# A change to a kernel

A Trainium2 kernel in Tile for eight cores. Each change is traced through the code before it is run; then its result is given, and at the end why.

## The inputs

From the reference program:

~~~python
kernel_name = 'mk_conv_attn_hybrid_d2_conv_nchw512_r2_f0da52'
~~~

The reference program's inputs, by name, type and shape, before any split over the cores:

~~~text
x: bfloat16 [16, 256, 32, 32]
L0_conv_norm_w: bfloat16 [256]
L0_conv_norm_b: bfloat16 [256]
L0_conv_qkv_w: bfloat16 [768, 256]
L0_conv_qkv_b: bfloat16 [768]
L0_conv_proj_w: bfloat16 [256, 256]
L0_conv_proj_b: bfloat16 [256]
L1_ffn_weight: bfloat16 [256, 256]
L1_ffn_bias: bfloat16 [256]
~~~

## The kernel

This version passes the check below.

~~~python
import concourse.bass as bass
import concourse.tile as tile
from concourse import mybir
from concourse.libnrt import PhysicalAddress, get_dma_mask_from_physical, logical_to_physical_core_id
from concourse.masks import make_identity
F32 = mybir.dt.float32
BF16 = mybir.dt.bfloat16
AF = mybir.ActivationFunctionType
OP = mybir.AluOpType
AX = mybir.AxisListType
ET = mybir.EngineType
N_IMG = 2
T = 1024
NT = 8
CHUNKS = [[(6, 2), (4, 2), (2, 2), (0, 2)], [(6, 2), (4, 2), (2, 2), (0, 2)]]
CHUNK_OF = [{i: c for c, (i0, n) in enumerate(ch) for i in range(i0, i0 + n)} for ch in CHUNKS]
LAST = (1, 3)
PARTS = [[[((0, 1), c)] for c in range(4)], [[((0, 1), 4)], [((0, 1), 5)], [((0, 1), 6)], [((0,), 7), ((1,), 8)]]]
VW = 260
HB = 2
REC_MIN, REC_MAX = 1e-15, 1e10
def input_shard_spec():
    return {"x": (("core_a", "core_b", "hbm"), None, None, None)}
def kernel(tc, ins, outs):
    nc = tc.nc
    x = ins["x"]
    out = outs[0].rearrange("(r b) (h p) y z -> b h p r (y z)", p=128, b=N_IMG)
    groups = [list(range(8))]
    with (
        tc.sbuf_pool(name="const", bufs=1) as cp,
        tc.sbuf_pool(name="img", bufs=2) as ip,
        tc.sbuf_pool(name="work", bufs=2) as wp,
        tc.sbuf_pool(name="small", bufs=6) as sp,
        tc.psum_pool(name="ps_s", bufs=2) as ps_s,
        tc.psum_pool(name="ps_a", bufs=2) as ps_a,
        tc.psum_pool(name="ps_m", bufs=2) as ps_m,
    ):
        nc.scalar.preload_act_table_set("natural_log_exp_and_others")
        X = [ip.tile([128, 2, T], BF16, name="X") for _ in range(N_IMG)]
        def load_x(b, h, eng):
            eng.dma_start(out=X[b][:, h, :], in_=x[b].rearrange("(h p) y z -> h p (y z)", p=128)[h])
        load_x(0, 0, nc.sync)
        load_x(0, 1, nc.scalar)
        wqkv = cp.tile([128, 6, 256], BF16, name="wqkv")
        nc.sync.dma_start(out=wqkv[:], in_=ins["L0_conv_qkv_w"].rearrange("(k p) c -> p k c", p=128))
        vrow = cp.tile([12, 128], BF16, name="vrow")
        nc.sync.dma_start(out=vrow[0:2, :], in_=ins["L0_conv_norm_w"].rearrange("(k p) -> k p", p=128))
        nc.sync.dma_start(out=vrow[2:4, :], in_=ins["L0_conv_norm_b"].rearrange("(k p) -> k p", p=128))
        nc.sync.dma_start(out=vrow[4:10, :], in_=ins["L0_conv_qkv_b"].rearrange("(k p) -> k p", p=128))
        nc.sync.dma_start(out=vrow[10:12, :], in_=ins["L1_ffn_bias"].rearrange("(k p) -> k p", p=128))
        wproj = cp.tile([128, 2, 256], BF16, name="wproj")
        nc.sync.dma_start(out=wproj[:], in_=ins["L0_conv_proj_w"].rearrange("(k p) c -> p k c", p=128))
        bp_row = cp.tile([1, 256], BF16, name="bp_row")
        nc.sync.dma_start(out=bp_row[:], in_=ins["L0_conv_proj_b"].rearrange("(o c) -> o c", o=1))
        load_x(1, 0, nc.sync)
        load_x(1, 1, nc.sync)
        wffn = cp.tile([128, 2, 256], BF16, name="wffn")
        nc.sync.dma_start(out=wffn[:], in_=ins["L1_ffn_weight"].rearrange("(k p) c -> p k c", p=128))
        wt = wp.tile([128, T], BF16, name="sq")
        nc.vector.memset(wt[:, 0:512], 0.0)
        ident = cp.tile([128, 128], BF16, name="ident")
        make_identity(nc, ident[:])
        gmat = cp.tile([128, 128], F32, name="gmat")
        nc.gpsimd.memset(gmat[:], 0.0)
        for g in range(4):
            nc.gpsimd.memset(gmat[32 * g:32 * g + 32, 32 * g:32 * g + 32], 1.0 / 32768)
        onesm = cp.tile([128, 128], F32, name="onesm")
        nc.gpsimd.memset(onesm[:], 1.0 / 65536)
        ones_bf = cp.tile([128, 128], BF16, name="ones_bf")
        nc.gpsimd.memset(ones_bf[:], 1.0)
        ones_f = cp.tile([128, 1], F32, name="ones_f")
        nc.gpsimd.memset(ones_f[:], 1.0)
        eps5 = cp.tile([128, 1], F32, name="eps5")
        nc.gpsimd.memset(eps5[:], 1e-5)
        neg1 = cp.tile([128, 1], F32, name="neg1")
        nc.gpsimd.memset(neg1[:], -1.0)
        V, TN = [], []
        for b in range(N_IMG):
            V.append([cp.tile([128, VW], BF16, name=f"V{b}{j}") for j in range(NT)])
            TN.append([cp.tile([128, VW], BF16, name=f"TN{b}{j}") for j in range(NT)])
            for j in range(NT):
                nc.gpsimd.memset(V[b][j][:, 256:257], 1.0)
                nc.gpsimd.memset(TN[b][j][:, 256:257], 1.0)
        OB = [[cp.tile([128, 2, n * 128], BF16, name=f"ob{b}{c}") for c, (_, n) in enumerate(CHUNKS[b])]
              for b in range(N_IMG)]
        flags = cp.tile([1, 2], mybir.dt.int32, name="flags")
        stage = [[cp.tile([128, 7, 2 * n * 128], BF16, name=f"stage{b}{c}") for c, (_, n) in enumerate(CHUNKS[b])]
                 for b in range(N_IMG)]
        stages = [t[:] for row in stage for t in row]
        def load_vecs():
            pv = ps_m.tile([128, 12], BF16, name="m")
            nc.tensor.transpose(pv[:], vrow[:], ident[0:12, 0:12])
            vf = cp.tile([128, 12], F32, name="vf")
            nc.vector.tensor_copy(out=vf[:], in_=pv[:])
            vecs = cp.tile([128, 12], BF16, name="vecs")
            nc.vector.tensor_copy(out=vecs[:], in_=pv[:])
            return vf, vecs
        A = cp.tile([128, 2, 256], BF16, name="A")
        wpT = cp.tile([128, 2, 256], BF16, name="wpT")
        wvp = cp.tile([128, 2, 256], BF16, name="wvp")
        kb = cp.tile([128, 2], F32, name="kb")
        bvb = cp.tile([128, 2, 128], BF16, name="bvb")
        def weights_qk():
            pm = ps_m.tile([128, 2, 256], F32, name="m")
            for hc in range(2):
                for k in range(2):
                    nc.tensor.matmul(pm[:, hc, :], lhsT=wqkv[:, k, hc * 128:hc * 128 + 128],
                                     rhs=wqkv[:, 2 + k, :], start=k == 0, stop=k == 1)
            nc.scalar.activation(A[:], pm[:], AF.Copy)
        def weights_kb():
            pk = ps_m.tile([128, 2], F32, name="m")
            for hc in range(2):
                for k in range(2):
                    nc.tensor.matmul(pk[:, hc:hc + 1], lhsT=wqkv[:, 2 + k, hc * 128:hc * 128 + 128],
                                     rhs=vecs[:, 4 + k:5 + k], start=k == 0, stop=k == 1)
            nc.vector.tensor_copy(out=kb[:], in_=pk[:])
        def weights_pt():
            pt = ps_m.tile([128, 2, 256], BF16, name="m")
            for a in range(2):
                for k in range(2):
                    nc.tensor.transpose(pt[:, k, a * 128:a * 128 + 128],
                                        wproj[:, a, k * 128:k * 128 + 128], ident[:])
            nc.scalar.activation(wpT[:], pt[:], AF.Copy)
        def weights_vp():
            pm = ps_m.tile([128, 2, 256], F32, name="m")
            for hc in range(2):
                for k in range(2):
                    nc.tensor.matmul(pm[:, hc, :], lhsT=wqkv[:, 4 + k, hc * 128:hc * 128 + 128],
                                     rhs=wpT[:, k, :], start=k == 0, stop=k == 1)
            nc.scalar.activation(wvp[:], pm[:], AF.Copy)
            for k in range(2):
                nc.vector.tensor_scalar(bvb[:, k, :], ones_bf[:], vf[:, 8 + k:9 + k], None, OP.mult)
        def warm(n):
            pw = ps_s.tile([128, T], F32, name="s")
            for _ in range(n):
                nc.tensor.matmul(pw[:, 0:512], lhsT=wt[:, 0:128], rhs=wt[:, 0:512], start=True, stop=True)
        tot = cp.tile([128, 2], F32, name="tot")
        def weights_ffn_sums():
            junk = wp.tile([128, T], BF16, name="sq")
            w = wffn[:].rearrange("p k c -> p (k c)")
            nc.scalar.activation(junk[:, 0:512], w, AF.Copy, accum_out=tot[:, 0:1])
            nc.scalar.activation(junk[:, 0:512], w, AF.Abs, accum_out=tot[:, 1:2])
        def weights_ffn():
            pm = ps_m.tile([128, 2], F32, name="m")
            nc.tensor.matmul(pm[:], lhsT=onesm[:], rhs=tot[:], start=True, stop=True)
            mg = cp.tile([128, 2], F32, name="mg")
            nc.vector.tensor_copy(out=mg[:], in_=pm[:])
            gt = wp.tile([128, 2, 256], BF16, name="z")
            lt = wp.tile([128, 2, 256], BF16, name="z")
            sg = cp.tile([128, 2, 256], BF16, name="sg")
            nc.gpsimd.tensor_scalar(gt[:], wffn[:], mg[:, 0:1], 0.0, OP.subtract, OP.is_gt)
            nc.gpsimd.tensor_scalar(lt[:], wffn[:], mg[:, 0:1], 0.0, OP.subtract, OP.is_lt)
            nc.gpsimd.tensor_tensor(sg[:], gt[:], lt[:], OP.subtract)
            g7 = cp.tile([128, 1], F32, name="g7")
            nc.vector.tensor_scalar(g7[:], mg[:, 1:2], 7.0, None, OP.mult)
            qb = cp.tile([128, 2], F32, name="qb")
            nc.vector.tensor_scalar(qb[:], vf[:, 10:12], 7.0, 192.0, OP.mult, OP.add)
            return sg, g7, qb
        def gn_sums(b, split):
            me = sp.tile([128, 2, 2], F32, name="gme")
            if split:
                junk = wp.tile([128, T], BF16, name="sq")
                nc.scalar.activation(junk[:], X[b][:, 1, :], AF.Copy, accum_out=me[:, 0, 1:2])
                nc.scalar.activation(junk[:], X[b][:, 1, :], AF.Square, accum_out=me[:, 1, 1:2])
            return me
        def gn_half(b, me, h):
            st = sp.tile([128, 2, 6], F32, name="gst")
            for n in range(2):
                nc.vector.bn_stats(out=st[:, n, :], in_=X[b][:, h, n * 512:n * 512 + 512])
            mv = sp.tile([128, 2], F32, name="gmv")
            nc.vector.bn_aggr(out=mv[:], in_=st[:])
            nc.vector.tensor_scalar(me[:, 0, h:h + 1], mv[:, 0:1], 1024.0, None, OP.mult)
            sq = sp.tile([128, 1], F32, name="gsq")
            nc.vector.scalar_tensor_tensor(sq[:], mv[:, 0:1], mv[:, 0:1], mv[:, 1:2], OP.mult, OP.add)
            nc.vector.tensor_scalar(me[:, 1, h:h + 1], sq[:], 1024.0, None, OP.mult)
        def gn_coef(im, me):
            nw, nb = vf[:, 0:2], vf[:, 2:4]
            pg = ps_m.tile([128, 4], F32, name="m")
            nc.tensor.matmul(pg[:], lhsT=gmat[:], rhs=me[:].rearrange("p a h -> p (a h)"), start=True, stop=True)
            msq = sp.tile([128, 2], F32, name="gmsq")
            nc.scalar.activation(msq[:], pg[:, 0:2], AF.Square)
            va = sp.tile([128, 2], F32, name="gva")
            nc.vector.scalar_tensor_tensor(va[:], msq[:], -1.0, pg[:, 2:4], OP.mult, OP.add)
            nc.vector.tensor_scalar(va[:], va[:], 0.0, 1e-5, OP.max, OP.add)
            rs = sp.tile([128, 2], F32, name="grs")
            nc.scalar.activation(rs[:], va[:], AF.Ln)
            nc.scalar.activation(rs[:], rs[:], AF.Exp, scale=-0.5)
            im.As = ip.tile([128, 2, 256], BF16, name="As")
            for h in range(2):
                nc.vector.tensor_scalar(im.As[:, h, :], A[:, h, :], rs[:, h:h + 1], nw[:, h:h + 1], OP.mult, OP.mult)
            s = ip.tile([128, 2], F32, name="gs")
            nc.vector.tensor_tensor(s[:], rs[:], nw, OP.mult)
            t = ip.tile([128, 2], F32, name="gt_")
            nc.vector.tensor_tensor(t[:], pg[:, 0:2], s[:], OP.mult)
            nc.vector.tensor_tensor(t[:], nb, t[:], OP.subtract)
            im.s, im.t = s, t
        def transpose_x(im, j):
            pt = ps_a.tile([128, 2, 256], BF16, name="a")
            for q in range(2):
                for h in range(2):
                    nc.tensor.transpose(pt[:, q, h * 128:h * 128 + 128],
                                        X[im.b][:, h, (j + q) * 128:(j + q) * 128 + 128], ident[:])
            nc.scalar.activation(im.t1[:, j:j + 2, :], pt[:], AF.Copy)
        class Image:
            pass
        def attn1_init(im):
            s, t = im.s, im.t
            im.Wv = ip.tile([128, 2, 256], BF16, name="Wv")
            tb = ip.tile([128, 2], BF16, name="gtb")
            im.gb = ip.tile([128, 2], F32, name="gb")
            nc.vector.tensor_copy(out=tb[:], in_=t[:])
            pk = ps_m.tile([128, 2], F32, name="m")
            for hc in range(2):
                for k in range(2):
                    nc.tensor.matmul(pk[:, hc:hc + 1], lhsT=A[:, k, hc * 128:hc * 128 + 128],
                                     rhs=tb[:, k:k + 1], start=k == 0, stop=k == 1)
            nc.vector.tensor_tensor(im.gb[:], pk[:], kb[:], OP.add)
            nc.vector.tensor_tensor(im.gb[:], im.gb[:], s[:], OP.mult)
            im.Gs = ip.tile([128, 2, T], BF16, name="Gs")
            im.rec = ip.tile([128, NT], F32, name="rec1")
            im.t1 = ip.tile([128, NT, 256], F32, name="t1")
            im.mv = ip.tile([128, NT, 2], F32, name="mv1")
            im.uT = ip.tile([128, 2, T], BF16, name="uT")
            im.E1, im.E2, im.lt, im.dg = [], {}, {}, {}
        def attn1_g(im, init=None):
            tiles = []
            for n in range(2):
                pg = ps_s.tile([128, 2, 512], F32, name="s")
                for hc in range(2):
                    for k in range(2):
                        nc.tensor.matmul(pg[:, hc, :], lhsT=im.As[:, k, hc * 128:hc * 128 + 128],
                                         rhs=X[im.b][:, k, n * 512:n * 512 + 512], start=k == 0, stop=k == 1)
                if n == 0:
                    attn1_init(im)
                for hc in range(2):
                    o, sc, bi = im.Gs[:, hc, n * 512:n * 512 + 512], im.s[:, hc:hc + 1], im.gb[:, hc:hc + 1]
                    if hc == 0:
                        nc.scalar.activation(o, pg[:, hc, :], AF.Identity, bias=bi, scale=sc)
                    else:
                        nc.vector.tensor_scalar(o, pg[:, hc, :], sc, bi, OP.mult, OP.add)
        def attn1_const(im):
            t = im.t
            for h in range(2):
                nc.vector.tensor_scalar(im.Wv[:, h, :], wvp[:, h, :], im.s[:, h:h + 1], None, OP.mult)
            tbb = ip.tile([128, 2, 128], BF16, name="tbb")
            for k in range(2):
                nc.vector.tensor_scalar(tbb[:, k, :], ones_bf[:], t[:, k:k + 1], None, OP.mult)
            pc = ps_m.tile([128, 256], F32, name="m")
            for k in range(2):
                nc.tensor.matmul(pc[:], lhsT=tbb[:, k, :], rhs=wvp[:, k, :], start=k == 0, stop=False)
            for k in range(2):
                nc.tensor.matmul(pc[:], lhsT=bvb[:, k, :], rhs=wpT[:, k, :], start=False, stop=False)
            nc.tensor.matmul(pc[:], lhsT=ones_bf[0:1, :], rhs=bp_row[:], start=False, stop=True)
            im.crow = ip.tile([128, 256], F32, name="crow")
            nc.vector.tensor_copy(out=im.crow[:], in_=pc[:])
        def attn1_s(im, j):
            b = im.b
            ps = ps_s.tile([128, T], F32, name="s")
            order = [(k, n) for n in range(2) for k in range(2)] if j == 0 else [(k, n) for k in range(2) for n in range(2)]
            for k, n in order:
                nc.tensor.matmul(ps[:, n * 512:n * 512 + 512], lhsT=X[b][:, k, j * 128:j * 128 + 128],
                                 rhs=im.Gs[:, k, n * 512:n * 512 + 512], start=k == 0, stop=k == 1)
            e = ip.tile([128, T], BF16, name=f"E{j}")
            nc.scalar.activation(e[:], ps[:], AF.Exp, scale=1.0 / 16)
            im.E1.append(e)
        def attn1_v(im, j):
            b = im.b
            pv = ps_a.tile([128, 512], F32, name="a")
            for k in range(2):
                nc.tensor.matmul(pv[:, 0:256], lhsT=X[b][:, k, j * 128:j * 128 + 128], rhs=im.Wv[:, k, :],
                                 start=k == 0, stop=k == 1)
            nc.vector.tensor_tensor(V[b][j][:, 0:256], pv[:, 0:256], im.crow[:], OP.add)
        def attn1_av(im, i, lhs=None):
            b = im.b
            pa = ps_a.tile([128, 512], F32, name="a")
            for j in range(NT):
                l = im.E1[j][:, i * 128:i * 128 + 128] if lhs is None else lhs[:, j * 128:j * 128 + 128]
                nc.tensor.matmul(pa[:, 0:257], lhsT=l, rhs=V[b][j][:, 0:257], start=j == 0, stop=j == NT - 1)
            nc.vector.reciprocal(im.rec[:, i:i + 1], pa[:, 256:257])
            nc.vector.scalar_tensor_tensor(im.t1[:, i, :], pa[:, 0:256], im.rec[:, i:i + 1], im.t1[:, i, :],
                                           OP.mult, OP.add)
            bs = sp.tile([128, 6], F32, name="bs")
            nc.vector.bn_stats(out=bs[:], in_=im.t1[:, i, :])
            nc.vector.bn_aggr(out=im.mv[:, i, :], in_=bs[:])
            if i % HB == HB - 1:
                ln1_vec(im, i - HB + 1)
        def attn1_check(im):
            lo = sp.tile([128, NT], F32, name="lo")
            okm = sp.tile([128, 1], F32, name="okm")
            nc.vector.tensor_scalar(lo[:], im.rec[:], REC_MIN, None, OP.is_ge)
            nc.vector.scalar_tensor_tensor(lo[:], im.rec[:], REC_MAX, lo[:], OP.is_le, OP.mult)
            nc.vector.tensor_reduce(out=okm[:], in_=lo[:], axis=AX.X, op=OP.min)
            pf = ps_m.tile([1, 1], F32, name="m")
            nc.tensor.matmul(pf[:], lhsT=okm[:], rhs=ones_f[:], start=True, stop=True)
            nc.vector.tensor_copy(out=flags[:, im.b:im.b + 1], in_=pf[:])
        def attn1_exact(im):
            b = im.b
            for j in range(0, NT, 2):
                transpose_x(im, j)
            for i in range(NT):
                ps = ps_s.tile([128, T], F32, name="s")
                for k in range(2):
                    for n in range(2):
                        nc.tensor.matmul(ps[:, n * 512:n * 512 + 512], lhsT=im.Gs[:, k, i * 128:i * 128 + 128],
                                         rhs=X[b][:, k, n * 512:n * 512 + 512], start=k == 0, stop=k == 1)
                mx = sp.tile([128, 1], F32, name="mx")
                nc.vector.tensor_reduce(out=mx[:], in_=ps[:], axis=AX.X, op=OP.max)
                nc.vector.tensor_scalar(mx[:], mx[:], -1.0 / 16, None, OP.mult)
                e = wp.tile([128, T], BF16, name="sq")
                nc.scalar.activation(e[:], ps[:], AF.Exp, bias=mx[:], scale=1.0 / 16)
                pt = ps_m.tile([128, T], BF16, name="m")
                for j in range(NT):
                    nc.tensor.transpose(pt[:, j * 128:j * 128 + 128], e[:, j * 128:j * 128 + 128], ident[:])
                et = wp.tile([128, T], BF16, name="sq")
                nc.vector.tensor_copy(out=et[:], in_=pt[:])
                attn1_av(im, i, et)
                if i % HB == HB - 1:
                    ln1_u(im, i - HB + 1)
                    attn2_s(im, i - 1)
                    attn2_s(im, i)
        def ln1_vec(im, i0):
            b, mv = im.b, im.mv
            va = mv[:, i0:i0 + HB, 1]
            pw = sp.tile([128, 2 * HB], F32, name="pw")
            rr = sp.tile([128, HB], F32, name="rr")
            nc.vector.tensor_scalar(pw[:, 0:HB], va, 1e-5, None, OP.add)
            nc.vector.reciprocal(rr[:], pw[:, 0:HB])
            nc.vector.scalar_tensor_tensor(rr[:], va, 256.0, rr[:], OP.mult, OP.mult)
            nc.vector.tensor_scalar(pw[:, HB:], rr[:], 1e-30, None, OP.max)
            ro = sp.tile([128, 2 * HB], F32, name="ro")
            nc.scalar.activation(pw[:], pw[:], AF.Ln)
            nc.scalar.activation(ro[:, 0:HB], pw[:, 0:HB], AF.Exp, scale=-0.5)
            nc.scalar.activation(ro[:, HB:], pw[:, HB:], AF.Exp, scale=0.5)
            gg = sp.tile([128, HB], F32, name="gg")
            nc.vector.tensor_scalar(gg[:], ro[:, HB:], 1e-12, None, OP.add)
            nc.vector.reciprocal(gg[:], gg[:])
            im.dg[i0] = []
            for q in range(HB):
                i = i0 + q
                nc.vector.tensor_scalar(TN[b][i][:, 0:256], im.t1[:, i, :], mv[:, i, 0:1], ro[:, q:q + 1],
                                        OP.subtract, OP.mult)
                d = wp.tile([128, 128], BF16, name="dg", bufs=4)
                nc.vector.tensor_scalar(d[:], ident[:], gg[:, q:q + 1], None, OP.mult)
                im.dg[i0].append(d)
        def ln1_u(im, i0):
            pu = ps_m.tile([128, 2, HB * 128], F32, name="m")
            for q in range(HB):
                for hc in range(2):
                    nc.tensor.matmul(pu[:, hc, q * 128:q * 128 + 128], lhsT=TN[im.b][i0 + q][:, hc * 128:hc * 128 + 128],
                                     rhs=im.dg[i0][q][:], start=True, stop=True)
            nc.scalar.activation(im.uT[:, :, i0 * 128:i0 * 128 + HB * 128], pu[:], AF.Copy)
        def attn2_s(im, i):
            uT = im.uT
            w = i * 128 + 128
            ps = ps_s.tile([128, T], F32, name="s")
            for k in range(2):
                for lo in range(0, w, 512):
                    hi = min(lo + 512, w)
                    nc.tensor.matmul(ps[:, lo:hi], lhsT=uT[:, k, i * 128:w], rhs=uT[:, k, lo:hi],
                                     start=k == 0, stop=k == 1)
            sq = wp.tile([128, T], BF16, name="sq")
            nc.scalar.activation(sq[:, 0:w], ps[:, 0:w], AF.Square)
            if im.b == 0:
                im.E2[i] = ip.tile([128, w], BF16, name=f"F{i}", bufs=1)
            else:
                im.E2[i] = ip.tile([128, T], BF16, name=f"E{i}")
            nc.scalar.activation(im.E2[i][:, 0:w], sq[:, 0:w], AF.Exp, bias=neg1[:])
        def attn2_t(im, i):
            if i <= 0:
                return
            w = i * 128
            pt = ps_m.tile([128, T], BF16, name="m")
            for j in range(i):
                nc.tensor.transpose(pt[:, j * 128:j * 128 + 128], im.E2[i][:, j * 128:j * 128 + 128], ident[:])
            im.lt[i] = wp.tile([128, (NT - 1) * 128], BF16, name="LT")
            if im.b == 0:
                nc.vector.tensor_copy(out=im.lt[i][:, 0:w], in_=pt[:, 0:w])
            else:
                nc.scalar.activation(im.lt[i][:, 0:w], pt[:, 0:w], AF.Copy)
        def attn2_av(im, i):
            b, c0 = im.b, i * 128
            pa = ps_a.tile([128, 512], F32, name="a")
            for n, j in enumerate([*range(i, NT), *range(i)]):
                lhs = im.E2[j][:, c0:c0 + 128] if j >= i else im.lt[i][:, j * 128:j * 128 + 128]
                nc.tensor.matmul(pa[:, 0:257], lhsT=lhs, rhs=TN[b][j][:, 0:257], start=n == 0, stop=n == NT - 1)
            c = CHUNK_OF[b][i]
            i0, n = CHUNKS[b][c]
            q = i - i0
            if c not in im.t3:
                im.t3[c] = wp.tile([128, 2, 256], BF16, name="t3")
                im.mv2[c] = sp.tile([128, n, 2], F32, name="mv2")
            t3, mv = im.t3[c], im.mv2[c]
            rec = sp.tile([128, 1], F32, name="rec2")
            nc.vector.reciprocal(rec[:], pa[:, 256:257])
            nc.vector.scalar_tensor_tensor(t3[:, q, :], pa[:, 0:256], rec[:], im.t1[:, i, :], OP.mult, OP.add)
            bs = sp.tile([128, 6], F32, name="bs")
            nc.vector.bn_stats(out=bs[:], in_=t3[:, q, :])
            nc.vector.bn_aggr(out=mv[:, q, :], in_=bs[:])
            last = (b, c) == LAST
            if last or q == 0:
                qs = range(q, q + 1) if last else range(n)
                r2 = sp.tile([128, 2], F32, name="r2")
                nc.scalar.activation(r2[:, 0:len(qs)], mv[:, qs[0]:qs[-1] + 1, 1], AF.Ln, bias=eps5[:])
                nc.scalar.activation(r2[:, 0:len(qs)], r2[:, 0:len(qs)], AF.Exp, scale=-0.5)
                if c not in im.z:
                    im.z[c] = wp.tile([128, 2, 256], BF16, name="z")
                for q in qs:
                    nc.vector.tensor_scalar(im.z[c][:, q, :], t3[:, q, :], mv[:, q, 0:1], r2[:, q - qs[0]:q - qs[0] + 1],
                                            OP.subtract, OP.mult)
        def ffn_t(im, c):
            n = CHUNKS[im.b][c][1]
            pz = ps_m.tile([128, 2, 2, n * 128], BF16, name="m")
            zT = wp.tile([128, 2, 256], BF16, name="zT")
            tT = wp.tile([128, 2, 256], F32, name="tT")
            im.zT[c], im.tT[c] = zT, tT
            def transposes(src, w, q):
                for h in range(2):
                    nc.tensor.transpose(pz[:, w, h, q * 128:q * 128 + 128], src[:, q, h * 128:h * 128 + 128], ident[:])
            def copies(lo, hi):
                nc.scalar.activation(zT[:, :, lo:hi], pz[:, 0, :, lo:hi], AF.Copy)
                nc.scalar.activation(tT[:, :, lo:hi], pz[:, 1, :, lo:hi], AF.Copy, bias=-192.0 / 7)
            if (im.b, c) == LAST:
                for q in reversed(range(n)):
                    transposes(im.t3[c], 1, q)
                    transposes(im.z[c], 0, q)
                    copies(q * 128, q * 128 + 128)
            else:
                for q in range(n):
                    transposes(im.t3[c], 1, q)
                for q in range(n):
                    transposes(im.z[c], 0, q)
                copies(0, n * 128)
        def ffn_mm(im, c, lo=0, hi=256):
            sg, g7, qb = W2
            py = ps_a.tile([128, 2, hi - lo], F32, name="a")
            qt = wp.tile([128, 2, 256], BF16, name="qt")
            for o in range(2):
                for k in range(2):
                    nc.tensor.matmul(py[:, o, :], lhsT=sg[:, k, o * 128:o * 128 + 128], rhs=im.zT[c][:, k, lo:hi],
                                     start=k == 0, stop=k == 1)
            for o in range(2):
                qo = qt[:, o, lo:hi]
                if o == 1 and (im.b, c, lo) == (*LAST, 0) and hi == 128:
                    nc.vector.tensor_scalar(qo, py[:, o, :], g7[:], qb[:, o:o + 1], OP.mult, OP.add)
                else:
                    nc.scalar.activation(qo, py[:, o, :], AF.Identity, bias=qb[:, o:o + 1], scale=g7[:])
                nc.vector.tensor_scalar(qo, qo, 185.0, 199.0, OP.max, OP.min)
                nc.vector.scalar_tensor_tensor(OB[im.b][c][:, o, lo:hi], qo, 1.0 / 7, im.tT[c][:, o, lo:hi],
                                               OP.mult, OP.add)
        def load_ok(b, engines):
            return nc.values_load(flags[0:1, b:b + 1], engines=engines, min_val=0, max_val=128)
        def place(arm):
            me = arm.logical % 8
            base = arm.logical - me
            return me, base, PhysicalAddress.from_phys(logical_to_physical_core_id(base, arm.node_id_4), node_id=arm.node_id_4)
        def send(cc, arm, b):
            me, base, dst = place(arm)
            for c in range(len(CHUNKS[b])):
                w = CHUNKS[b][c][1] * 128
                for hs, sem in PARTS[b][c]:
                    lo, hi = hs[0] * w, (hs[-1] + 1) * w
                    cc.remote_dma(stage[b][c][:, me - 1, lo:hi], OB[b][c][:].rearrange("p h t -> p (h t)")[:, lo:hi],
                                  remote_sem=cc.sems[sem], pid=dst.pnc, routing_id=dst.rid,
                                  dma_engine_mask=get_dma_mask_from_physical(arm.pa.phys, dst.phys))
        def tokens(b, c):
            i0, n = CHUNKS[b][c]
            return slice(i0 * 128, (i0 + n) * 128)
        def store_own(eng, b, c):
            for hs, _ in PARTS[b][c]:
                h = slice(hs[0], hs[-1] + 1)
                eng.dma_start(out=out[b, h, :, 0, tokens(b, c)].rearrange("h p t -> p h t"), in_=OB[b][c][:, h, :])
        def gather(cc):
            for arm in tc.SwitchCoreId([ET.Pool, ET.SP], n=128):
                me, base, dst = place(arm)
                if me:
                    for b in range(N_IMG):
                        with tc.If(load_ok(b, [ET.Pool]) >= 128):
                            send(cc, arm, b)
                    continue
                cc.wait_entry_barrier(synchronizes=stages)
                inc = 0
                for r in range(1, 8):
                    m = get_dma_mask_from_physical(logical_to_physical_core_id(base + r, arm.node_id_4), dst.phys)
                    inc += bin(m).count("1")
                for b in range(N_IMG):
                    for c in range(len(CHUNKS[b])):
                        store_own(nc.sync, b, c)
                        w = CHUNKS[b][c][1] * 128
                        st = stage[b][c][:].rearrange("p r (h t) -> h p r t", h=2)
                        for hs, sem in PARTS[b][c]:
                            lo, hi = hs[0] * w, (hs[-1] + 1) * w
                            cc.wait_inc(cc.sems[sem], inc, acquire=[stage[b][c][:, :, lo:hi]])
                            for h in hs:
                                nc.sync.dma_start(out=out[b, h, :, 1:8, tokens(b, c)], in_=st[h])
        def fallback(cc, ims):
            engines = [ET.PE, ET.Activation, ET.DVE, ET.Pool]
            ok = load_ok(0, engines) + load_ok(1, engines)
            with tc.If(ok < 256):
                for im in ims:
                    im.E2, im.lt, im.dg, im.t3, im.mv2, im.z, im.zT, im.tT = {}, {}, {}, {}, {}, {}, {}, {}
                    attn1_exact(im)
                    for p in range(-1, NT + 3):
                        step2(im, p)
                    for c in range(len(CHUNKS[im.b])):
                        store_own(nc.gpsimd, im.b, c)
                ok = [load_ok(b, [ET.Pool]) for b in range(N_IMG)]
                for arm in tc.SwitchCoreId([ET.Pool], n=128):
                    for b in range(N_IMG):
                        if arm.logical % 8:
                            with tc.If(ok[b] < 128):
                                send(cc, arm, b)
        with tc.collective(replica_groups=groups, shared_outs=stages, sems=9) as cc:
            ia, ib = Image(), Image()
            for b, im in enumerate((ia, ib)):
                im.b = b
                im.t3, im.mv2, im.z, im.zT, im.tT = {}, {}, {}, {}, {}
            def step2(im, p):
                if 0 <= p + 1 < NT:
                    attn2_t(im, NT - 2 - p)
                if 0 <= p < NT:
                    attn2_av(im, NT - 1 - p)
                if p >= 3 and p % 2 == 1:
                    ffn_t(im, (p - 3) // 2)
                if p >= 4 and p % 2 == 0:
                    c = (p - 4) // 2
                    if (im.b, c) == LAST:
                        ffn_mm(im, c, 128, 256)
                        ffn_mm(im, c, 0, 128)
                    else:
                        ffn_mm(im, c)
            with tc.manual_schedule(engines={ET.PE, ET.DVE, ET.Activation}):
                warm(10)
                me0 = gn_sums(0, True)
                gn_half(0, me0, 0)
                vf, vecs = load_vecs()
                weights_qk()
                gn_coef(ia, me0)
                weights_pt()
                warm(2)
                weights_kb()
                attn1_g(ia)
                weights_vp()
                attn1_s(ia, 0)
                attn1_const(ia)
                me1 = gn_sums(1, False)
                for j in range(1, NT):
                    attn1_s(ia, j)
                    attn1_v(ia, j - 1)
                    if j in (2, 3, 4, 5):
                        transpose_x(ia, 2 * (j - 2))
                    if j in (2, 3):
                        gn_half(1, me1, j - 2)
                    if j == 5:
                        gn_coef(ib, me1)
                attn1_v(ia, 7)
                attn1_g(ib)
                weights_ffn_sums()
            def scores_b(j):
                attn1_s(ib, j)
                attn1_v(ib, j)
            def run(im, ops):
                for op in ops.split():
                    n = int(op[1:])
                    if op[0] == "s":
                        attn1_s(im, n)
                        attn1_v(im, n)
                    else:
                        {"v": attn1_av, "u": ln1_u, "r": attn2_s, "p": step2, "x": transpose_x}[op[0]](im, n)
            if True:
                attn1_const(ib)
                run(ia, "v0")
                run(ib, "s0")
                run(ia, "v1")
                run(ib, "s1 x0")
                run(ia, "v2")
                run(ib, "s2 x2")
                W2 = weights_ffn()
                run(ia, "v3 u0")
                run(ib, "s3 x4")
                run(ia, "r0 r1 v4")
                run(ib, "s4 x6")
                run(ia, "v5 u2")
                run(ib, "s5")
                run(ia, "r2 r3 v6")
                run(ib, "s6")
                run(ia, "v7 u4")
                run(ib, "s7")
                run(ia, "r4 r5")
                run(ib, "v0 v1 v2")
                run(ia, "u6")
                attn1_check(ia)
                run(ib, "v3")
                run(ia, "r6 r7")
                run(ib, "u0 v4 r0 r1")
                run(ia, "p-1")
                run(ib, "v5")
                run(ia, "p0")
                run(ib, "u2 v6")
                run(ia, "p1")
                run(ib, "r2 r3 v7")
                run(ia, "p2")
                run(ib, "u4")
                run(ia, "p3")
                run(ib, "r4 r5")
                run(ia, "p4")
                run(ib, "u6")
                attn1_check(ib)
                run(ia, "p5")
                run(ib, "r6 r7")
                run(ia, "p6 p7")
                run(ib, "p-1")
                run(ia, "p8")
                run(ib, "p0")
                run(ia, "p9")
                run(ib, "p1")
                run(ia, "p10")
                run(ib, "p2 p3 p4 p5 p6 p7 p8 p9 p10")
            gather(cc)
            fallback(cc, [ia, ib])
~~~

## The check

Each version is built for the chip and then run in the instruction-level simulator with its race detector on. The run must end, and the outputs must be finite and agree with the reference within bounds. A version can fail by a data race, a semaphore race, a deadlock, NaN or inf, wrong values, a read of memory that it has not written, or a refusal by the build. The simulator fills memory that was never written with NaN and refuses most reads of bytes that still belong to an earlier tile. Tile gives a tile its slot at its first write; tiles of one tag take their slots in the order in which the code first writes them, while other ready work may be reordered; a deadlock over slots is found when the kernel is built. The race detector takes semaphore waits and drains, with what follows from them, as order. Queue order serves between TensorE's matmuls and transposes, except in the row-tile case below; on another engine it does not order a compute instruction's write after an earlier compute instruction's read, whatever the distance. It also counts as data races, when nothing orders them, two engines on one PSUM bank and 32-partition quadrant, reads included; two matmuls from different row tiles of one tiling mode into one bank and quadrant; and two Pool instructions in which different Q7 cores both read or both write the same 16 partitions, the cores being counted from each operand's start partition. A wait on an engine's compute instruction covers its earlier compute instructions. Most reads of SBUF or PSUM bytes last written under another tensor's name are refused, padding included.

## Change 1, to the kernel above

~~~diff
--- before.py
+++ after.py
@@ -183,8 +183,7 @@
             nc.vector.scalar_tensor_tensor(va[:], msq[:], -1.0, pg[:, 2:4], OP.mult, OP.add)
             nc.vector.tensor_scalar(va[:], va[:], 0.0, 1e-5, OP.max, OP.add)
             rs = sp.tile([128, 2], F32, name="grs")
-            nc.scalar.activation(rs[:], va[:], AF.Ln)
-            nc.scalar.activation(rs[:], rs[:], AF.Exp, scale=-0.5)
+            nc.gpsimd.tensor_scalar(rs[:], va[:], -0.5, None, OP.pow)
             im.As = ip.tile([128, 2, 256], BF16, name="As")
             for h in range(2):
                 nc.vector.tensor_scalar(im.As[:, h, :], A[:, h, :], rs[:, h:h + 1], nw[:, h:h + 1], OP.mult, OP.mult)
~~~

### Trace

1. The diff has one hunk, in `gn_coef`. Two ScalarE activations, `Ln` from `va` into `rs` and `Exp` with scale -0.5 in place on `rs`, become one `nc.gpsimd.tensor_scalar(rs[:], va[:], -0.5, None, OP.pow)`. It touches the SBUF tiles `va` (tag "gva") and `rs` (tag "grs"), both [128, 2] F32 in pool `small` with bufs=6. No PSUM tile, shape or index changes.

2. Values. The old pair computes exp(-0.5·ln(va)) = va^-0.5, and the new line computes va^-0.5 directly. The line before, `nc.vector.tensor_scalar(va[:], va[:], 0.0, 1e-5, OP.max, OP.add)`, makes va at least 1e-5. The power therefore lies at or below about 316, with neither a zero base nor a negative one. The results agree to well inside bf16 rounding, since `im.As` is bf16.

3. Operand legality. Could GpSimd be handed a PSUM operand? `va` comes from `sp.tile` and `rs` from `sp.tile`, both SBUF; `pg` is read only by the Square activation and by VectorE instructions. The Trainium skill's PSUM page bars GpSimd from PSUM, and this instruction has no PSUM operand.

4. Is the operator form accepted on Pool? `nc.gpsimd.tensor_scalar(gt[:], wffn[:], mg[:, 0:1], 0.0, OP.subtract, OP.is_gt)` already uses `tensor_scalar` there, with two ops. The form with `None` as second scalar and one op appears on VectorE: `nc.vector.tensor_scalar(g7[:], mg[:, 1:2], 7.0, None, OP.mult)`. What remains is `OP.pow` on Pool. The Trainium skill does not say which ALU ops Pool's `tensor_scalar` takes; it describes the elementwise path there as software computing in fp32. No printed line shows `pow`, so a refusal remains a residual risk rather than a traced fault.

5. Scheduling. The calls `gn_coef(ia, me0)` and `gn_coef(ib, me1)` stand inside `tc.manual_schedule(engines={ET.PE, ET.DVE, ET.Activation})`. Pool is absent from that set, so the new instruction is placed by the ordinary scheduler while the three listed engines keep written order. Can that make a cycle? DVE runs va, then waits on Pool for rs, then writes `im.As`. Pool's instruction needs only va and a slot of "grs". Pool's earlier work includes the constant memsets and `make_identity`, none depending on `gn_coef`'s outputs. `weights_ffn` puts its Pool work after the block, and it depends on `mg`, which comes from `tot`; its written place is after both `gn_coef` calls. The Pool instructions in `gather` need flags, also later. No wait closes back on rs.

6. Slots. Tag "grs" has 6 slots, and two calls use two. No reuse occurs, so no release can be outstanding. Tag "gva" is likewise used twice.

7. Order of accesses. va is written by DVE (in place) and read by Pool: a cross-engine read after write, for which Tile emits a semaphore. rs is written by Pool and read by DVE in both `im.As` lines and in `nc.vector.tensor_tensor(s[:], rs[:], nw, OP.mult)`; Tile tracks these through the tile access history too. va is not rewritten after Pool reads it. None of this sits inside `tile_critical`.

8. Q7 cores. Could Pool's new instruction conflict with a neighbouring Pool one? Its operands start at partition 0 and span 128, so core k serves 16k to 16k+15 on both sides. It writes rs, which no other Pool instruction touches, and reads va, written by DVE. The memsets of `gmat` starting at partition 32g write other bytes, but for g above 0 different Q7 cores write the same 16 partitions as this instruction; the pair is ordered, since `va` comes from `pg`, whose matmul reads `gmat`. No bytes overlap, and the pair is ordered.

9. Activation table. The removed Ln and Exp were one use of `preload_act_table_set("natural_log_exp_and_others")`. That set still serves the Square in `gn_coef`, the Exp in `attn1_s` and the Ln in `ln1_vec`. Removing a use leaves the others covered, and the set holds both exp and ln.

10. Removed waits. The ScalarE instructions made Activation wait for va and DVE wait for Activation after Square. Did that order anything else? `pg` is read by ScalarE's Square and by the DVE line that produces `va`, in one bank; that DVE line reads `msq`, so it follows Square by dependency. The later DVE read of `pg` in `t` also follows. The bank stays ordered.

11. Weighing: no traced step reaches a fault. The riskiest access is the Pool write of `rs` read by DVE, closed by Tile's dependency on the `rs` tile in `nc.vector.tensor_scalar(im.As[:, h, :], ...)`. The leftover doubt is `pow` on Pool being refused. The version is expected to pass.

Verdict before the run: it passes the check (chance of passing: 84 in 100).

### Result

The version was refused by the build.

~~~text
AssertionError: tensor_scalar on nc.gpsimd: op0=pow and op1=bypass must each be one of bypass, add, subtract, mult, max, min, is_equal, is_gt, is_ge, is_le, is_lt, the Pool engine's TENSOR_SCALAR op set (neuron-cc: NCC_IXCG966 "Instruction engine check failed (Pool)"; a bit-vector op pair is a Vector-engine-only form there, NCC_IBIR766). not_equal and the bit-vector ops run on nc.vector.tensor_scalar; divide, pow, mod and abs_max on neither engine's tensor_scalar
~~~

## Trying a fix

The message refuses `tensor_scalar` on `nc.gpsimd` with `op0=pow` and `op1=bypass`: Pool's set holds bypass, add, subtract, mult, max, min and comparisons. The added line `nc.gpsimd.tensor_scalar(rs[:], va[:], -0.5, None, OP.pow)` in `gn_coef` asks for exactly that. Step 4 left this open as a risk. The message also bars pow from the Vector engine's `tensor_scalar`, so changing the engine is no cure. A repair that keeps the aim of the change supplies va^-0.5 without Ln and Exp, from permitted operators. Newton rounds y = y(1.5 - 0.5·va·y²) need only mult and add on Pool, and `nc.vector.reciprocal` gives the start 2/(1+va). No other printed line uses pow.

~~~diff
--- before.py
+++ after.py
@@ -184,5 +184,11 @@
             nc.vector.tensor_scalar(va[:], va[:], 0.0, 1e-5, OP.max, OP.add)
             rs = sp.tile([128, 2], F32, name="grs")
-            nc.gpsimd.tensor_scalar(rs[:], va[:], -0.5, None, OP.pow)
+            nc.gpsimd.tensor_scalar(rs[:], va[:], 0.5, 0.5, OP.mult, OP.add)
+            nc.vector.reciprocal(rs[:], rs[:])
+            for _ in range(16):
+                nc.gpsimd.tensor_tensor(msq[:], rs[:], rs[:], OP.mult)
+                nc.gpsimd.tensor_tensor(msq[:], msq[:], va[:], OP.mult)
+                nc.gpsimd.tensor_scalar(msq[:], msq[:], -0.5, 1.5, OP.mult, OP.add)
+                nc.gpsimd.tensor_tensor(rs[:], rs[:], msq[:], OP.mult)
             im.As = ip.tile([128, 2, 256], BF16, name="As")
             for h in range(2):
~~~

Every Pool operator is now mult or add. The start 2/(1+va) never exceeds va^-0.5, so the rounds converge from below; sixteen suffice from the clamp 1e-5 up to about 1e5. `msq` is dead after `va`, so no space is added. Each instruction reads its predecessor's result, which orders the in-place writes. The new risks are 64 more Pool multiply-adds per call and the DVE-Pool exchange under the manual schedule, where no cycle shows. Passing is likely. Chance of passing: 87 in 100.

The patched version passed the check.

The pass confirms that `gn_coef` builds and meets the bounds with mult and add on Pool; the patched version was not run on a chip. The patch cures the fault for the check and gives up the single instruction. "Every Pool operator is now mult or add" holds only for the patched lines: `weights_ffn` uses `OP.subtract` there. The "64 more Pool multiply-adds" are 64 more Pool instructions, 48 of them plain products.

## Why change 1 failed

The rule is one on the form of the instruction: each ALU operator of a GpSimd `tensor_scalar` has to be in the set that the builder allows for that engine, whatever the operands hold. It comes from the build's message. Before the change, `AF.Ln` and `AF.Exp` on ScalarE formed the power, so no `tensor_scalar` carried pow.

On a chip. The build refuses this version, so no program exists and nothing reaches a chip.

The trace in hindsight. Step 4 reached the right place and then let it go. It asked whether Pool accepts the operator, noted that "no printed line shows `pow`", and filed this as "a residual risk rather than a traced fault"; step 11 then forecast a pass. The step found `tensor_scalar` on Pool with other ops, and the form with `None` on VectorE alone; it had no evidence that Pool takes pow. The two printed Pool `tensor_scalar` calls use `OP.subtract` with `OP.is_gt` or `OP.is_lt`, all inside the permitted set, so they supported nothing about pow. The kernel's own code was a hint: it builds the -0.5 power from `AF.Ln` and `AF.Exp` at every place and never uses pow. The op set itself is a builder rule not printed in the kernel, but someone who knows it would see the refusal from the one added line.

The steps on slots, ordering and values do not bear on the refusal.

To carry over. When a change moves arithmetic to GpSimd's `tensor_scalar`, check each of the two ALU ops against the set that engine's instruction accepts, apart from the operands; a call with other ops already in the kernel does not vouch for a new op such as pow.
